# A change to a kernel

A Trainium2 kernel in raw Bass. Each change is traced through the code before it is run; then its result is given, and at the end why.

## The inputs

From the reference program:

~~~python
kernel_name = 'mk_seq_postln_d2_jaxref_r8_2be78f'
~~~

The reference program's inputs, by name, type and shape:

~~~text
L0_attn_x: float32 [1, 1024, 512]
L0_attn_A_log: float32 [512, 16]
L0_attn_D: float32 [512]
L0_attn_x_proj_w: float32 [48, 512]
L0_attn_dt_proj_w: float32 [512, 16]
L0_attn_dt_proj_b: float32 [512]
L0_ffn_W_gate: float16 [1792, 512]
L0_ffn_W_up: float16 [1792, 512]
L0_ffn_W_down: float16 [512, 1792]
L1_attn_wq: float32 [512, 512]
L1_attn_wk: float32 [512, 512]
L1_attn_wv: float32 [512, 512]
L1_attn_wo: float32 [512, 512]
L1_ffn_gate_qweight: int32 [64, 1376]
L1_ffn_gate_scales: float16 [4, 1376]
L1_ffn_gate_zeros: int32 [4, 172]
L1_ffn_up_qweight: int32 [64, 1376]
L1_ffn_up_scales: float16 [4, 1376]
L1_ffn_up_zeros: int32 [4, 172]
L1_ffn_down_qweight: int32 [172, 512]
L1_ffn_down_scales: float16 [11, 512]
L1_ffn_down_zeros: int32 [11, 64]
~~~

## The kernel

This version passes the check below. Parts that the changes do not touch are left out, as marked.

~~~python
import concourse.bass as bass
from concourse import mybir
from contextlib import ExitStack
import itertools
P = 128
T = 1024
TT = T // P
D = 512
DC = D // P
NS = 16
DTR = 16
F0 = 1792
# ... lines 13 to 16 left out
NH = 32
HD = D // NH
NP = NH // 2
GH = 4
NG = NH // GH
HALF = 512
# ... lines 23 to 31 left out
class Tally:
    def __init__(self, eng, sem):
        self.eng, self.sem, self.at = eng, sem, 0
    def done(self, ins):
        ins.then_inc(self.sem, 1)
        self.at = self.at + 1
        self.eng.wait_ge(self.sem, self.at)
    def loop(self, i, per):
        self.base = self.at
        self.at = self.base + i * per
    def end(self, passes, per):
        self.at = self.base + passes * per
def build(nc, x_fm, a_log, d_skip, xw, dtw, wg0, wu0, wd0, wq, wk, wv, wo,
# ... lines 45 to 49 left out
    ds = bass.ds
    ctx = ExitStack()
    with ctx:
# ... lines 53 to 57 left out
        def small(name, shape, dt=f32):
            return ctx.enter_context(nc.sbuf_tensor(name, shape, dt))
        def sem(name):
            return ctx.enter_context(nc.semaphore(name))
        ps = ctx.enter_context(nc.psum_tensor("ps", [P, 8, HALF], f32))
        def banks(a, n):
            return ps[:, a:a + n, :].rearrange("p b n -> p (b n)")
# ... lines 65 to 80 left out
        wd0_sb = view(186, M0 * D, f16).rearrange("p (m d) -> p m d", m=M0)
        xtok = view(16, TT * D, f32).rearrange("p (i d) -> p i d", i=TT)
# ... lines 83 to 88 left out
        wraw = view(0, 2 * DC * D, f32).rearrange("p (b c d) -> p b c d", b=2, c=DC)
        wsp = view(120, 4 * 2 * DC * D, f16).rearrange("p (w s c d) -> p w s c d", w=4, s=2, c=DC)
        ident_sb = small("ident_sb", [P, P])
        ident64 = small("ident64", [P, SUB], f16)
        b_tok = small("b_tok", [P, TT, NS], f16)
        c_dram = nc.dram_tensor("c_rows", [NS, T], f32, kind="Internal").ap()
        alog_sb = small("alog_sb", [P, DC, NS])
        negA = small("negA", [P, DC, NS])
        dskip_sb = small("dskip_sb", [P, DC])
        series_sb = small("series_sb", [P, 1])
        square_sb = small("square_sb", [P, 1])
        xw_sb = small("xw_sb", [P, DC, 2 * NS + DTR])
        dtw_sb = small("dtw_sb", [2 * NS + DTR + 1, D])
        xn = view(152, 2 * D, f32).rearrange("p (b d) -> p b d", b=2)
        st6 = small("st6", [P, 6])
        mv = small("mv", [P, 2, 2])
        eps_sb = small("eps_sb", [P, 1])
        sdev = small("sdev", [P, 2])
        rstd = small("rstd", [P, 2])
        shift = small("shift", [P, 2])
        tok_stack = view(0, 2 * NH * 64, f16).rearrange("p (w h d) -> p w h d", w=2, h=NH)
        rot_a = view(188, 2 * D, f32).rearrange("p (w h d) -> p w h d", w=2, h=NH)
        rot_b = view(192, 2 * D, f32).rearrange("p (w h d) -> p w h d", w=2, h=NH)
        q_st = view(48, NP * T, f16).rearrange("p (r t) -> p r t", r=NP)
        k_st = view(80, NP * T, f16).rearrange("p (r t) -> p r t", r=NP)
        v_tok = view(156, TT * D, f32).rearrange("p (i d) -> p i d", i=TT)
# ... lines 115 to 118 left out
        o_tok = view(32, TT * D, f32).rearrange("p (i d) -> p i d", i=TT)
# ... lines 120 to 128 left out
        cos_sb = small("cos_sb", [P, TT, HD])
        sin_sb = small("sin_sb", [P, TT, HD])
        mask_sb = view(156, 2 * P, f32).rearrange("p (s n) -> p s n", s=2)
        picks_sb = view(157, 2 * P, f32).rearrange("p (s n) -> p s n", s=2)
        mask_b = small("mask_b", [P, 2, P], bf16)
        picks_b = small("picks_b", [P, 2, P], bf16)
        b_parts = [x[:].rearrange("p s n -> p (s n)").bitcast(f32).rearrange("p (q n) -> p q n", q=TT) for x in (mask_b, picks_b)]
        ident_h = small("ident_h", [P, P], f16)
        skips = small("skips", [P, DC, SUB])
# ... lines 138 to 177 left out
        def exp_units(half, j):
            lo, hi = query_cols(half, j)
            return [(0, 1)] if 2 * (hi - lo) <= HALF else [(0,), (1,)]
# ... lines 181 to 185 left out
        START = {'s': 36, 'k': 0, 't': 1, 'o': -1, 'v': -2, 'n': 1}
        def attention_order():
            of_group = {
# ... lines 189 to 192 left out
                "t": [("turn", half) for half in range(2)],
                "o": [("out", half) for half in range(2)]}
            order = []
            for period in range(-2, NG + 2):
                taken = dict.fromkeys(of_group, 0)
                for letter in PATTERN:
                    steps = of_group[letter]
                    g, at = divmod(period * len(steps) + START[letter] + taken[letter], len(steps))
                    taken[letter] += 1
                    kind, half, *rest = steps[at]
# ... lines 203 to 206 left out
                        order.append(("keep", g, half))
            return order
        ORDER = attention_order()
        IN_RING = [step for step in ORDER if step[0] in ("search", "turn", "out")]
        RING_AT = {step: EARLY + n for n, step in enumerate(IN_RING)}
        def ring_bank(n):
            return n % 2 if n < EARLY else (n - EARLY) % RING
        NB = 2 * DC + DC
        w_words = [view(kb, NB * P, i32) for kb in (156, 162)]
        w_scales = [view(kb, NB * P, f16) for kb in (168, 171)]
        w_zeros = [view(kb, NB * P // PACK, i32) for kb in (180, 181)]
        w_nib = view(182, NB * P, i32)
        w_full = view(80, NB * P, f32)
        z_nib = view(196, NB * P // 2, f16).bitcast(u8)
        o_half = view(198, D, f16)
        gu = [view(kb, 2 * 2 * DC * P, f16).rearrange("p (s b n) -> p s b n", s=2, b=2 * DC) for kb in (56, 60)]
        wd1 = view(124, 2 * M1 * D, f16).rearrange("p (s m d) -> p s m d", s=2, m=M1)
        h1h = view(102, M1 * T, f16).rearrange("p (m t) -> p m t", m=M1)
        h1l = view(32, M1 * T, f16).rearrange("p (m t) -> p m t", m=M1)
        sg1 = view(0, 2 * T, f32).rearrange("p (b t) -> p b t", b=2)
        h132 = view(8, 2 * T, f32).rearrange("p (b t) -> p b t", b=2)
        shift_sb = small("shift_sb", [P, 1], i32)
        ld_shift = sem("ld_shift")
        ld_w1 = [sem("ld_w1_0"), sem("ld_w1_1")]
        w1_nib, w1_full, w1_scaled, w1_high, w1_low = (
# ... lines 232 to 237 stand in the diff
        warm_set = sem("warm_set")
        ld_wraw = [sem(f"ld_wraw{w}") for w in range(4)]
        consts_made = sem("consts_made")
        xp_done, dtin_done, negA_done = sem("xp_done"), sem("dtin_done"), sem("negA_done")
        dtl_done, z_abs, softlog, dt_done = sem("dtl_done"), sem("z_abs"), sem("softlog"), sem("dt_done")
        c_stored = sem("c_stored")
        def part_of(rows, k):
            return rows.rearrange("p (r k t) -> p k r t", r=2, k=2)[:, k]
        def whole(c):
            return c + 2
        c_loaded = [sem(f"c_loaded{n}") for n in range(NS)]
        b_kept, b_turned, b_high, diag_built, ident64_made = (
            sem("b_kept"), sem("b_turned"), sem("b_high"), sem("diag_built"), sem("ident64_made"))
        b_low, b_copied = sem("b_low"), sem("b_copied")
        diag_by_act, diag_by_pool = sem("diag_by_act"), sem("diag_by_pool")
        ACT_PIECES = {2: (6, 0), 3: (6, 1), 4: (8, 0), 5: (8, 1), 8: (11, 0), 9: (11, 1), 10: (14, 0), 11: (14, 1)}
        POOL_PIECES = {1: (7, 0), 3: (7, 1), 5: (12, 0), 7: (12, 1), 9: (15, 0), 11: (15, 1)}
        BUILT = {0: (2,), 1: (4,), 2: (5,), 4: (9,), 5: (10,), 6: (13,)}
        BY_DVE = [0, 1] + [n for later in BUILT.values() for n in later]
        BY_ACT = [n for n, e in ACT_PIECES.values() if e]
        BY_POOL = [3] + [n for n, e in POOL_PIECES.values() if e]
        skips_made, y_last = sem("skips_made"), sem("y_last")
        z_pos, dtx_done, dtx_turned, tok_high_done, tok_low_done = (
            sem("z_pos"), sem("dtx_done"), sem("dtx_turned"), sem("tok_high_done"), sem("tok_low_done"))
        dA_done, dbx_done, scan_done, hc_done = sem("dA_done"), sem("dbx_done"), sem("scan_done"), sem("hc_done")
        y_added, y_taken = sem("y_added"), sem("y_taken")
        POOL_SUMS = DC * NS - 2
        def squares(c):
            return dt_[:, c % 2, :] if c == 1 else banks(DT_BANK[c], 2)
        x_kept = sem("x_kept")
        ln_in, ln_taken, var_done, sdev_done, x_normed = sem("ln_in"), sem("ln_taken"), sem("var_done"), sem("sdev_done"), sem("x_normed")
# ... lines 269 to 279 left out
        dve_own, act_own = sem("dve_own"), sem("act_own")
        block = ctx.enter_context(nc.Block())
        @block.sync
        def _(sp):
# ... lines 284 to 286 left out
            for dst, src in ((dtw_sb[2 * NS:, :], dtw), (ident_sb[:], ident), (dskip_sb[:], d_skip),
                             (alog_sb[:], a_log.rearrange("(c p) n -> p c n", p=P))):
                sp.dma_start(dst, src).then_inc(ld_small, 16)
# ... lines 290 to 303 left out
            sp.wait_ge(ln_in, TT)
            for w, src in enumerate((wq, wk, wv, wo)):
                if w >= 2:
                    sp.wait_ge(w_low, w - 1)
                sp.dma_start(wraw[:, w % 2], src.rearrange("(c p) d -> p c d", p=P)).then_inc(ld_wraw[w], 16)
            for dst, src in ((cos_sb[:], cos.rearrange("(i p) d -> p i d", p=P)),
                             (sin_sb[:], sin.rearrange("(i p) d -> p i d", p=P))):
                sp.dma_start(dst, src).then_inc(ld_tab, 16)
# ... lines 312 to 315 left out
            def put_rows(g, half):
                sp.wait_ge(ring_read, RING_AT["turn", g, half] + 1)
# ... lines 318 to 320 left out
            def load_words(m, slot):
                sp.dma_start(w_words[slot][:], w1_q[ds(m, 1)].rearrange("m r n -> (m r) n")).then_inc(ld_w1[slot], 16)
                sp.dma_start(w_zeros[slot][:], w1_z[ds(m, 1), :].broadcast_to([P, NB * P // PACK])).then_inc(ld_w1[slot], 16)
            def load_scales(m, slot):
                sp.dma_start(w_scales[slot][:], w1_s[ds(m, 1), :].broadcast_to([P, NB * P])).then_inc(ld_w1[slot], 16)
# ... lines 326 to 338 left out
            with sp.Fori(1, M1 // 2) as k:
# ... lines 340 to 346 left out
            for t in range(TT):
                sp.wait_ge(x_normed, 3 * TT + t + 1)
# ... lines 349 to 352 left out
        def _(pe):
            pe.wait_ge(warm_set, 1)
            for _ in range(9):
                nc.tensor.matmul(banks(0, 1), warm[:, 0:P], warm[:], start=True, stop=True)
# ... lines 357 to 371 left out
            def dt_linear(c, halves=(0, 1)):
                for h in halves:
                    last = nc.tensor.matmul(banks(DT_BANK[c] + h, 1), dtw_sb[2 * NS:, c * P:(c + 1) * P],
# ... lines 375 to 443 left out
                        residual(c)
                    if n == LAG + 1 and c:
                        pe.wait_ge(y_taken, c)
                        residual(c)
                    for lag in SUM_LAGS[c > 0].get(n, (LAG,)):
                        if i >= lag:
                            add_y(i - lag)
            for n in range(NS - LAG, NS):
                add_y((DC - 1) * NS + n)
            def norm_stage(ln, make, turn=True, straight=False, between=None):
                def produce(t, u, first):
                    if not first:
                        pe.wait_ge(ln_taken if ln else x_normed, TT * max(ln - 1, 0) + t + 1 - len(LN_BANKS[ln]))
                    make(t, LN_BANKS[ln][t % 4] if ln == 0 else u).then_inc(ln_in, 1)
                def turn_tile(t, u, first):
                    pe.wait_ge(x_normed, TT * ln + t + 1)
                    if not first:
                        pe.wait_ge(xl_done, TT * ln + t - 1)
                    for c in range(DC):
                        last = nc.tensor.transpose(ps[:, 2 + u, c * P:(c + 1) * P], xn[:, u, c * P:(c + 1) * P], ident_sb[:])
                    last.then_inc(x_turned, 1)
                produce(0, 0, True)
                produce(1, 1, True)
                for t in range(2, TT if straight else 4):
                    produce(t, t % 2, ln == 0 and t < 4)
# ... lines 469 to 479 stand in the diff
                    turn_tile(TT - 2, 0, False)
                    turn_tile(TT - 1, 1, False)
            def turn_residual(t, u):
                for c in range(DC):
                    last = nc.tensor.transpose(ps[:, u, c * P:(c + 1) * P], xT[:, c, t * P:(t + 1) * P], ident_sb[:])
                return last
            def project(w, src_h, src_l, t, bank, signal):
                for c in range(DC):
                    for part, s in ((src_h, 0), (src_l, 0), (src_h, 1)):
                        last = nc.tensor.matmul(banks(bank, 1), part[:, c, ds(t * P, P)], wsp[:, w, s, c, :],
                                                start=(c == 0 and part is src_h and s == 0), stop=(c == DC - 1 and s == 1))
                return last.then_inc(signal, 1) if signal is not None else last
            def first_projections():
                pe.wait_ge(xl_done, TT + 1)
                pe.wait_ge(w_low, 4)
                project(0, xh, xl, 0, qkv_bank(0, 0), q_proj)
                project(1, xh, xl, 0, qkv_bank(0, 1), k_proj)
            def gate_up0(n, lo=0, hi=HALF):
                h, m = divmod(n, M0)
                gate, up = unit_banks(unit0_slot(n))
                before = unit0_before(n)
                for w, bank, free, signal in ((wg0_sb, gate, silu_done, gate_done), (wu0_sb, up, h_done, up_done)):
                    if before is not None:
                        pe.wait_ge(free, before + 1)
                    for c in range(DC):
                        for part in (xh, xl):
                            last = nc.tensor.matmul(banks(bank, 1)[:, lo:hi], w[:, c, m * P:(m + 1) * P], part[:, c, h * HALF + lo:h * HALF + hi],
                                                    start=(c == 0 and part is xh), stop=(c == DC - 1 and part is xl))
                    if hi == HALF:
                        last.then_inc(signal, 1)
            def turn_first(t):
                if t >= 4:
                    pe.wait_ge(x_normed, (1, 2, 5, 6)[t - 4])
                pe.wait_ge(y_taken, DC + t // 4)
                pe.wait_ge(y_last, 1 + t // 4)
                turn_residual(t, LN_BANKS[0][t]).then_inc(ln_in, 1)
            def turn_normed(t):
                pe.wait_ge(x_normed, t + 1)
# ... lines 518 to 548 left out
            def down0(t, u):
                for m in range(M0):
# ... lines 551 to 556 left out
                    for part in (hh, hl):
                        last = nc.tensor.matmul(banks(u, 1), part[:, m, ds(t * P, P)], wd0_sb[:, m, :],
# ... lines 559 to 563 left out
            turned = banks(6, 2).bitcast(f16)
# ... lines 565 to 578 left out
            def search(g, half, k, n):
                i, key, w, heads = SEARCH[half][k]
                bank = ring_slot(n)
                for at, (r, b) in enumerate(heads):
                    rows = slice(64 * b, 64 * b + 64)
                    dst = ps[:, bank, at * w:at * w + w]
# ... lines 585 to 621 left out
            def keys(g, half, j, pairs, e):
# ... lines 623 to 626 left out
                lo, hi = query_cols(half, j)
                for at, r in enumerate(pairs):
                    for b in range(2):
                        rows = slice(64 * b, 64 * b + 64)
                        last = nc.tensor.matmul(ps[:, 3 + 2 * (e % 2) + b, at * (hi - lo):(at + 1) * (hi - lo)],
                                                k_st[rows, 2 * g + r, j * P:(j + 1) * P], q_st[rows, 2 * g + r, lo:hi], start=True, stop=True)
                last.then_inc(st_full, 1)
            def values(g, half, j):
# ... lines 635 to 642 left out
                lo, hi = query_cols(half, j)
                for a in range(GH):
                    last = nc.tensor.matmul(ps[32 * a:32 * a + 32, 7, lo - HALF * half:HALF], v_ring[g % 2][:, j, a, :],
                                            p_t[n % 4][:, a, 0:hi - lo], start=(j == 0), stop=(j == 4 * half + 3))
                last.then_inc(pv_step, 1)
            def turn_out(g, half, n):
                pe.wait_ge(o_kept, 2 * g + half + 1)
                bank = ring_slot(n)
                for b in range(4):
                    i = 4 * half + b
                    last = nc.tensor.transpose(ps[:, bank, b * P:(b + 1) * P], o_raw[:, i * P:(i + 1) * P], ident_sb[:])
# ... lines 654 to 658 left out
            for kind, g, half, *at in ORDER:
                if kind == "keys":
                    keys(g, half, *at, e)
                    e += 1
                elif kind == "values":
                    values(g, half, *at)
                elif kind == "search":
                    search(g, half, *at, RING_AT[kind, g, half, *at])
                elif kind == "turn":
# ... lines 668 to 677 left out
            def second_out(t):
                pe.wait_ge(ol_done, t + 1 if t < 2 else TT)
                if t >= 4:
                    pe.wait_ge(ln_taken, TT + t - 3)
                project(3, oh, ol, t, LN_BANKS[2][t % 4], None).then_inc(ln_in, 1)
            def second_turn(t):
                pe.wait_ge(x_normed, 2 * TT + t + 1)
# ... lines 685 to 689 left out
            def gate_up1(m, u, halves=(0, 1), first=False, only=(0, 1), chunks=tuple(range(DC))):
                for w, bank, free, signal in ((0, 4 - 4 * u, silu1_done, gate1_done), (1, 6 - 4 * u, h1_done, up1_done)):
# ... lines 692 to 695 left out
                    for c in chunks:
                        for s, part in ((0, x3h), (0, x3l), (1, x3h)):
                            for h in halves:
                                last = nc.tensor.matmul(banks(bank + h, 1), gu[u][:, s, w * DC + c, :],
                                                        part[:, c, h * HALF:(h + 1) * HALF],
                                                        start=(c == 0 and s == 0 and part is x3h), stop=(c == DC - 1 and s == 1))
                    if halves != (0,):
                        last.then_inc(signal, 1)
            for t in range(4):
                second_out(t)
            for t in range(4):
                second_turn(t)
                second_out(t + 4)
            second_turn(4)
            pe.wait_ge(w1_low, 1)
            pe.wait_ge(xl_done, 2 * TT + TT // 2)
            gate_up1(0, 0, (0,), first=True, only=(0,))
            second_turn(5)
            second_turn(6)
            pe.wait_ge(ln_taken, TT + 7)
            gate_up1(0, 0, (0,), first=True, only=(1,), chunks=(0, 1))
            second_turn(7)
            gate_up1(0, 0, (0,), first=True, only=(1,), chunks=(2, 3))
            pe.wait_ge(xl_done, 3 * TT)
            gate_up1(0, 0, (1,), first=True)
            for m in range(1, 3):
                pe.wait_ge(w1_low, m + 1)
                gate_up1(m, m % 2, first=(m == 1))
            with pe.Fori(1, M1 // 2) as k:
# ... lines 725 to 736 stand in the diff
            pe.wait_ge(h1l_done, M1 - 1)
            norm_stage(3, down1, turn=False)
        @block.scalar
        def _(act):
            own = Tally(act, act_own)
            nc.scalar.preload_act_table_set("natural_log_exp_and_others")
            act.wait_ge(consts_made, 4)
            def keep_dt_in(k):
                act.wait_ge(xp_done, k + 1)
                nc.scalar.copy(part_of(dt_in[2 * NS:2 * NS + DTR, :], k),
                               ps[2 * NS:2 * NS + DTR, 6 + k, :].rearrange("p (r t) -> p r t", r=2)).then_inc(dtin_done, 1)
            def soft_first(k, part):
                e, d, small, log = (part_of(x, k) for x in (e_[:], dt_[:, 0, :], small_e[:], log_e[:]))
                if part == 0:
                    act.wait_ge(dtl_done, k + 1)
                    nc.scalar.activation(e, ps[:, DT_BANK[0] + k, :].rearrange("p (r t) -> p r t", r=2), ACT.Abs).then_inc(z_abs, 1)
                    act.wait_ge(z_abs, k + 1)
                    own.done(nc.scalar.activation(e, e, ACT.Exp, scale=-1.0))
                elif part == 1:
                    nc.scalar.activation(d, e, ACT.Square, bias=square_sb[:], scale=3.0 ** -0.5).then_inc(softlog, 1)
                else:
                    nc.scalar.activation(small, e, ACT.Relu, bias=series_sb[:], scale=-1.0).then_inc(softlog, 1)
                    nc.scalar.activation(log, e, ACT.Ln, bias=1.0).then_inc(softlog, 1)
            def soft_log(c, part):
                if part == 0:
                    act.wait_ge(dtl_done, whole(c))
                    act.wait_ge(dt_done, whole(c - 1))
                    nc.scalar.activation(e_[:], banks(DT_BANK[c], 2), ACT.Abs).then_inc(z_abs, 1)
                    act.wait_ge(z_abs, whole(c))
                    own.done(nc.scalar.activation(e_[:], e_[:], ACT.Exp, scale=-1.0))
                elif part == 1:
                    if c > 1:
                        act.wait_ge(z_pos, c)
                    nc.scalar.activation(squares(c), e_[:], ACT.Square, bias=square_sb[:], scale=3.0 ** -0.5).then_inc(softlog, 1)
                elif part == 4:
                    nc.scalar.activation(small_e[:], e_[:], ACT.Relu, bias=series_sb[:], scale=-1.0).then_inc(softlog, 1)
                elif part == 2:
                    nc.scalar.activation(log_e[:], e_[:], ACT.Ln, bias=1.0).then_inc(softlog, 1)
                else:
                    act.wait_ge(dtx_turned, whole(c - 1))
                    nc.scalar.activation(dtx[:], banks(DT_BANK[c], 2), ACT.Relu).then_inc(z_pos, 1)
            def tok_high(c):
                act.wait_ge(dtx_turned, whole(c))
                nc.scalar.copy(dtx_tok[c % 2][:, 0].rearrange("p q d -> p (q d)"), banks(TURN_BANK[c], 2)).then_inc(tok_high_done, 1)
# ... lines 781 to 786 left out
            def tok_high_first(k):
                act.wait_ge(dtx_turned, k + 1)
                nc.scalar.copy(dtx_tok[0][:, 0, 4 * k:4 * k + 4, :].rearrange("p q d -> p (q d)"), banks(TURN_BANK[0] + k, 1)).then_inc(tok_high_done, 1)
            keep_dt_in(0)
            act.wait_ge(ld_small, 4 * 16)
            own.done(nc.scalar.activation(negA[:], alog_sb[:], ACT.Exp))
# ... lines 793 to 802 left out
            for c in range(DC):
                act.wait_ge(dt_done, whole(c))
                def step(n):
# ... lines 806 to 808 left out
                    nc.scalar.activation(dA[i % 3][:], dt_[:, c % 2, :], ACT.Exp, scale=negA[:, c, n:n + 1]).then_inc(dA_done, 1)
                def diag_piece(n, e):
                    if n == BY_ACT[0] and e == 0:
                        act.wait_ge(b_copied, 2)
                    for q in range(TT):
                        last = nc.scalar.activation(diag[n][:, e, q, :], ident64[:], ACT.Identity, scale=b_parts[e][:, q, n:n + 1])
# ... lines 815 to 836 left out
            def norm_stage(ln, turn=True):
                def high(t, u):
                    act.wait_ge(x_turned, TT * ln + t + 1)
                    nc.scalar.copy(XH[ln][:, :, ds(t * P, P)], ps[:, 2 + u, :].rearrange("p (c t) -> p c t", c=DC)).then_inc(xh_done, 1)
                def root(t, u):
                    act.wait_ge(var_done, TT * ln + t + 1)
                    nc.scalar.activation(sdev[:, u:u + 1], mv[:, u, 1:2], ACT.Sqrt, bias=eps_sb[:]).then_inc(sdev_done, 1)
                root(0, 0)
                root(1, 1)
                with act.Fori(0, TT // 2 - 1) as k:
                    for u in range(2):
                        if turn:
                            high(2 * k + u, u)
                        root(2 * k + u + 2, u)
                if turn:
# ... lines 852 to 854 left out
            def first_root(t):
                act.wait_ge(var_done, t + 1)
                nc.scalar.activation(sdev[:, t % 2:t % 2 + 1], mv[:, t % 2, 1:2], ACT.Sqrt, bias=eps_sb[:]).then_inc(sdev_done, 1)
            def first_normalise(t):
                u = t % 2
                act.wait_ge(shift_made, t + 1)
                if t >= 2:
                    act.wait_ge(x_kept, t - 1)
                    act.wait_ge(x_turned, t - 1)
                nc.scalar.activation(xn[:, u, :], banks(LN_BANKS[0][t], 1), ACT.Identity, bias=shift[:, u:u + 1],
                                     scale=rstd[:, u:u + 1]).then_inc(x_normed, 1)
# ... lines 866 to 871 left out
            def gate_taken(n):
# ... lines 873 to 875 left out
                nc.scalar.activation(sg[:, n % 4, :], banks(unit_banks(unit0_slot(n))[0], 1), ACT.Silu).then_inc(silu_done, 1)
# ... lines 877 to 912 left out
            def keep_queries(t):
                act.wait_ge(q_turned, t + 1)
                nc.scalar.copy(q_st[:, :, ds(t * P, P)], banks(6, 2).bitcast(f16).rearrange("p (r t) -> p r t", r=NP)).then_inc(q_kept, 1)
            def stack(t, first):
# ... lines 917 to 924 left out
                nc.scalar.mul(v_tok[:, t, :], banks(qkv_bank(t, 2), 1), 1.0 / WS).then_inc(v_kept, 1)
# ... lines 926 to 931 left out
            def keep_out(g, half):
# ... lines 933 to 935 left out
                nc.scalar.copy(o_raw[:, half * HALF:(half + 1) * HALF], banks(7, 1)).then_inc(o_kept, 1)
            def exponentials(g, half, j, pairs, e):
# ... lines 938 to 941 left out
                lo, hi = query_cols(half, j)
                bank, w = 3 + 2 * (e % 2), hi - lo
                if len(pairs) == 1:
                    dst, src = p_t[n % 4][:, 2 * pairs[0]:2 * pairs[0] + 2, 0:w], ps[:, bank:bank + 2, 0:w]
                else:
                    dst = p_t[n % 4][:, :, 0:w].rearrange("p (r b) w -> p b r w", r=2)
                    src = ps[:, bank:bank + 2, 0:2 * w].rearrange("p b (r w) -> p b r w", r=2)
                nc.scalar.activation(dst, src, ACT.Exp, scale=float(HD) ** -0.5).then_inc(exp_done, 1)
            e = 0
            for kind, g, half, *at in ORDER:
                if kind == "keys":
                    exponentials(g, half, *at, e)
# ... lines 954 to 962 left out
            def weights_high(m, u, first=False):
# ... lines 964 to 967 left out
                nc.scalar.mul(wd1[:, 0, m, :], w_full[:, 2 * DC * P:], WS).then_inc(w1_high, 1)
            weights_high(1, 1, True)
            def second_root(t):
                act.wait_ge(var_done, 2 * TT + t + 1)
                nc.scalar.activation(sdev[:, t % 2:t % 2 + 1], mv[:, t % 2, 1:2], ACT.Sqrt, bias=eps_sb[:]).then_inc(sdev_done, 1)
            def second_normalise(t):
                u = t % 2
                act.wait_ge(shift_made, TT + t + 1)
                act.wait_ge(x_kept, 2 * TT + t - 1)
                if t >= 2:
                    act.wait_ge(x_turned, 2 * TT + t - 1)
                nc.scalar.activation(xn[:, u, :], xtok[:, t, :], ACT.Identity, bias=shift[:, u:u + 1],
                                     scale=rstd[:, u:u + 1]).then_inc(x_normed, 1)
# ... lines 981 to 995 left out
            def ffn1(m, u, first):
# ... lines 997 to 999 left out
                nc.scalar.activation(sg1[:, u, :], banks(4 - 4 * u, 2), ACT.Silu, scale=1.0 / WS).then_inc(silu1_done, 1)
# ... lines 1001 to 1005 left out
            with act.Fori(1, M1 // 2) as k:
# ... lines 1007 to 1010 left out
            norm_stage(3, turn=False)
        @block.gpsimd
        def _(pool):
            def diag_piece(n, e):
                mask64 = ident64[:].unsqueeze(1).broadcast_to([P, TT, SUB])
                ins = nc.gpsimd.tensor_tensor(diag[n][:, e], mask64, b_parts[e][:, :, n:n + 1].broadcast_to([P, TT, SUB]), ALU.mult)
# ... lines 1017 to 1021 left out
            for c in range(DC):
                for n in range(NS):
# ... lines 1024 to 1031 left out
                    nc.gpsimd.tensor_tensor(hC[i % 4][:], hst[i % 3][:], c_all[:, n, :], ALU.mult).then_inc(hc_done, 1)
                    if c == 0 and n in POOL_PIECES:
                        diag_piece(*POOL_PIECES[n])
            def keep(ln):
                with pool.Fori(0, TT // 2) as k:
                    for u in range(2):
                        pool.wait_ge(x_normed, TT * ln + 2 * k + u + 1)
                        nc.gpsimd.tensor_copy(xtok[:, 2 * k + u, :], xn[:, u, :]).then_inc(x_kept, 1)
# ... lines 1040 to 1049 left out
            def stack(t):
                for w in range(2):
                    pool.wait_ge(roped, 2 * t + w + 1)
                    nc.gpsimd.tensor_tensor(rot_a[:, w], rot_a[:, w], rot_b[:, w], ALU.add).then_inc(rope_summed, 1)
                for w in range(2):
                    pool.wait_ge(stack_high, 2 * t + w + 1)
                    at = 16 if w == 0 else 32
                    nc.gpsimd.tensor_tensor(tok_stack[:, w, :, at:at + HD], rot_a[:, w], tok_stack[:, w, :, 0:HD],
                                            ALU.subtract).then_inc(stack_low, 1)
            with pool.Fori(0, TT) as t:
# ... lines 1060 to 1076 left out
            for g in range(NG):
                for j in range(TT):
# ... lines 1079 to 1081 left out
                    if j == 3 and g == NG - 1:
                        pool.wait_ge(w1_full, 1)
                        nc.gpsimd.tensor_tensor(w_full[:], w_full[:], w_scales[0][:], ALU.mult).then_inc(w1_scaled, 1)
            pool.wait_ge(w1_full, 2)
            nc.gpsimd.tensor_tensor(w_full[:], w_full[:], w_scales[1][:], ALU.mult).then_inc(w1_scaled, 1)
            keep(2)
            with pool.Fori(1, M1 // 2) as k:
                for u in range(2):
                    pool.wait_ge(w1_full, 2 * k + u + 1)
                    nc.gpsimd.tensor_tensor(w_full[:], w_full[:], w_scales[u][:], ALU.mult).then_inc(w1_scaled, 1)
            pool.wait_ge(w1_full, M1)
            nc.gpsimd.tensor_tensor(w_full[:], w_full[:], w_scales[0][:], ALU.mult).then_inc(w1_scaled, 1)
        @block.vector
        def _(dve):
            own = Tally(dve, dve_own)
# ... lines 1097 to 1102 left out
            nc.vector.tensor_tensor(ident64[:], ident_sb[:, 0:SUB], ident_sb[:, SUB:P], ALU.add).then_inc(ident64_made, 1)
            nc.vector.tensor_scalar(dskip_sb[:], dskip_sb[:], 1.0, None, ALU.add).then_inc(consts_made, 1)
            dve.wait_ge(ident64_made, 1)
            dve.wait_ge(consts_made, 5)
            for c in range(DC):
                nc.vector.tensor_scalar(skips[:, c, :], ident64[:], dskip_sb[:, c:c + 1], None, ALU.mult).then_inc(skips_made, 1)
# ... lines 1109 to 1112 left out
            def first_dt(k, part):
                e, d, small, log = (part_of(x, k) for x in (e_[:], dt_[:, 0, :], small_e[:], log_e[:]))
                if part == 0:
                    dve.wait_ge(softlog, 3 * k + 1)
                    own.done(nc.vector.scalar_tensor_tensor(d, d, 13.0 / 16, e, ALU.add, ALU.mult))
                elif part == 1:
                    dve.wait_ge(softlog, 3 * k + 3)
                    own.done(nc.vector.copy_predicated(log, small.bitcast(mybir.dt.uint16), d))
                elif part == 2:
                    nc.vector.scalar_tensor_tensor(d, ps[:, DT_BANK[0] + k, :].rearrange("p (r t) -> p r t", r=2), 0.0, log,
                                                   ALU.max, ALU.add).then_inc(dt_done, 1)
                else:
                    dve.wait_ge(dt_done, k + 1)
                    at = lambda x: x.rearrange("p (r q t) -> p r q t", r=2, q=TT)[:, :, 4 * k:4 * k + 4, :]
                    nc.vector.tensor_tensor(dtx[:, k * HALF:(k + 1) * HALF].rearrange("p (q r t) -> p r q t", q=TT // 2, r=2),
                                            at(dt_[:, 0, :]), at(xT[:, 0, :]), ALU.mult).then_inc(dtx_done, 1)
# ... lines 1129 to 1137 left out
            def build_diag(n):
                mask64 = ident64[:].unsqueeze(1).broadcast_to([P, TT, SUB])
                nc.vector.tensor_tensor(diag[n][:, 0], mask64, b_all[:, :, n:n + 1].broadcast_to([P, TT, SUB]), ALU.mult)
                nc.vector.tensor_tensor(diag[n][:, 1], mask64, b_rest[:, :, n:n + 1].broadcast_to([P, TT, SUB]),
                                        ALU.mult).then_inc(diag_built, 1)
            def make_dt(c, part):
                d = dt_[:, c % 2, :]
                if part == 0:
                    dve.wait_ge(softlog, 3 * whole(c) - 2)
                    own.done(nc.vector.scalar_tensor_tensor(d, squares(c), 13.0 / 16, e_[:], ALU.add, ALU.mult))
                elif part == 1:
                    dve.wait_ge(softlog, 3 * whole(c))
                    own.done(nc.vector.copy_predicated(log_e[:], small_e[:].bitcast(mybir.dt.uint16), d))
                elif part == 2:
                    dve.wait_ge(z_pos, c)
                    nc.vector.tensor_tensor(d, dtx[:], log_e[:], ALU.add).then_inc(dt_done, 1)
                else:
                    dve.wait_ge(dt_done, whole(c))
                    nc.vector.tensor_tensor(dtx[:].rearrange("p (q r t) -> p r q t", q=TT, r=2), d.rearrange("p (r q t) -> p r q t", q=TT, r=2),
                                            xT[:, c, :].rearrange("p (r q t) -> p r q t", q=TT, r=2), ALU.mult).then_inc(dtx_done, 1)
            def scan(n, c):
# ... lines 1159 to 1163 left out
                nc.vector.tensor_tensor_scan(hst[i % 3][:], dA[i % 3][:], banks(2 * (i % 2), 2), 0.0, ALU.mult, ALU.add).then_inc(scan_done, 1)
            def take_last():
                dve.wait_ge(y_added, NS * DC)
                for h in range(2):
                    nc.vector.tensor_copy(xT[SUB:P, DC - 1, h * HALF:(h + 1) * HALF], ps[SUB * h:SUB * h + SUB, 7, :]).then_inc(y_last, 1)
            def last_products():
                for i in range(POOL_SUMS, DC * NS):
# ... lines 1171 to 1175 left out
                    nc.vector.tensor_tensor(hC[i % 4][:], hst[i % 3][:], c_all[:, n, :], ALU.mult).then_inc(hc_done, 1)
            def tok_low(c):
                dve.wait_ge(tok_high_done, whole(c))
                rest, high = (dtx_tok[c % 2][:, s].rearrange("p q d -> p (q d)") for s in (1, 0))
                nc.vector.tensor_tensor(rest, banks(TURN_BANK[c], 2), high, ALU.subtract).then_inc(tok_low_done, 1)
            def first_low(k):
                dve.wait_ge(tok_high_done, k + 1)
                rest, high = (dtx_tok[0][:, s, 4 * k:4 * k + 4, :].rearrange("p q d -> p (q d)") for s in (1, 0))
                nc.vector.tensor_tensor(rest, banks(TURN_BANK[0] + k, 1), high, ALU.subtract).then_inc(tok_low_done, 1)
# ... lines 1185 to 1206 left out
            take_last()
            def norm_stage(ln, scale, turn=True):
                def bank(t):
                    return banks(LN_BANKS[ln][t % len(LN_BANKS[ln])], 1)
                def take(t):
                    dve.wait_ge(ln_in, TT * ln + t + 1)
                    if scale is None:
                        return
                    dve.wait_ge(x_kept, TT * (ln - 1) + t + 1)
                    src = xtok[:, t, :]
                    if ln == 3:
                        nc.vector.tensor_scalar(o_half[:], bank(t), scale, None, ALU.mult).then_inc(ln_taken, 1)
                        dve.wait_ge(ln_taken, TT * (ln - 1) + t + 1)
                        own.done(nc.vector.tensor_tensor(src, src, o_half[:], ALU.add))
                    else:
                        nc.vector.scalar_tensor_tensor(src, bank(t), scale, src, ALU.mult, ALU.add).then_inc(ln_taken, 1)
                        dve.wait_ge(ln_taken, TT * (ln - 1) + t + 1)
                def stats(t):
                    return nc.vector.bn_stats(st6[:], bank(t) if scale is None else xtok[:, t, :])
                def variance(t, u):
                    nc.vector.bn_aggr(mv[:, u, :], st6[:]).then_inc(var_done, 1)
                    dve.wait_ge(var_done, TT * ln + t + 1)
                def root_taken(t, u):
                    dve.wait_ge(sdev_done, TT * ln + t + 1)
                    own.done(nc.vector.reciprocal(rstd[:, 0:1], sdev[:, u:u + 1]))
                def normalise(t, u):
                    if ln == 3 and t >= 2:
                        dve.wait_ge(out_stored[u], 16 * (t // 2))
                    elif ln or t >= 2:
                        dve.wait_ge(x_kept, TT * ln + t - 1)
                        if turn or t < 2:
                            dve.wait_ge(x_turned, TT * ln + t - 1)
                    src = bank(t) if scale is None else xtok[:, t, :]
                    nc.vector.tensor_scalar(xn[:, u, :], src, mv[:, u, 0:1], rstd[:, 0:1], ALU.subtract, ALU.mult).then_inc(x_normed, 1)
                def low(t, u):
                    dve.wait_ge(xh_done, TT * ln + t + 1)
                    nc.vector.tensor_tensor(XL[ln][:, :, ds(t * P, P)], ps[:, 2 + u, :].rearrange("p (c t) -> p c t", c=DC),
                                            XH[ln][:, :, ds(t * P, P)], ALU.subtract).then_inc(xl_done, 1)
# ... lines 1245 to 1251 stand in the diff
                        own.done(stats(t + 1))
                    if t:
                        dve.wait_ge(x_normed, TT * ln + t)
                    root_taken(t, u)
                    if more:
                        variance(t + 1, 1 - u)
                    normalise(t, u)
                    if turn and t:
# ... lines 1260 to 1265 stand in the diff
                own.done(nc.vector.bn_stats(st6[:], banks(LN_BANKS[0][t], 1)))
                if t >= 2:
                    dve.wait_ge(sdev_done, t - 1)
                nc.vector.bn_aggr(mv[:, t % 2, :], st6[:]).then_inc(var_done, 1)
                dve.wait_ge(var_done, t + 1)
            def first_shift(t):
                u = t % 2
                dve.wait_ge(sdev_done, t + 1)
                if t >= 2:
                    dve.wait_ge(x_normed, t - 1)
                own.done(nc.vector.reciprocal(rstd[:, u:u + 1], sdev[:, u:u + 1]))
                nc.vector.scalar_tensor_tensor(shift[:, u:u + 1], mv[:, u, 0:1], -1.0, rstd[:, u:u + 1], ALU.mult, ALU.mult).then_inc(shift_made, 1)
            def first_rest(t):
                dve.wait_ge(xh_done, t + 1)
                nc.vector.tensor_tensor(xl[:, :, t * P:(t + 1) * P], ps[:, 2 + t % 2, :].rearrange("p (c t) -> p c t", c=DC),
                                        xh[:, :, t * P:(t + 1) * P], ALU.subtract).then_inc(xl_done, 1)
            def product(n):
                dve.wait_ge(silu_done, n + 1)
                dve.wait_ge(up_done, n + 1)
                if n >= 4:
                    dve.wait_ge(hl_done, n - 3)
                nc.vector.tensor_tensor(h32[:, n % 4, :], sg[:, n % 4, :], banks(unit_banks(unit0_slot(n))[1], 1), ALU.mult).then_inc(h_done, 1)
            def product_rest(n):
                h, m = divmod(n, M0)
                dve.wait_ge(hh_done, n + 1)
                at = slice(h * HALF, (h + 1) * HALF)
                nc.vector.tensor_tensor(hl[:, m, at], h32[:, n % 4, :], hh[:, m, at], ALU.subtract).then_inc(hl_done, 1)
            def weight_low(w):
                dve.wait_ge(w_high, w + 1)
                nc.vector.scalar_tensor_tensor(wsp[:, w, 1], wraw[:, w % 2], WS, wsp[:, w, 0], ALU.mult, ALU.subtract).then_inc(w_low, 1)
# ... lines 1296 to 1323 left out
            def rope(w, t):
# ... lines 1325 to 1327 left out
                src = banks(qkv_bank(t, w), 1).rearrange("p (h d) -> p h d", h=NH)
                h2 = HD // 2
                tab = lambda x, a, b: x[:, t, a:b].unsqueeze(1).broadcast_to([P, NH, b - a])
                nc.vector.tensor_tensor(rot_a[:, w], src, tab(cos_sb, 0, HD), ALU.mult)
                nc.vector.tensor_tensor(rot_b[:, w, :, 0:h2], src[:, :, h2:HD], tab(sin_sb, 0, h2), ALU.mult)
                nc.vector.tensor_tensor(rot_b[:, w, :, h2:HD], src[:, :, 0:h2], tab(sin_sb, h2, HD), ALU.mult).then_inc(roped, 1)
            def keep_keys(t):
                dve.wait_ge(k_turned, t + 1)
                nc.vector.tensor_copy(k_st[:, :, ds(t * P, P)], banks(6, 2).bitcast(f16).rearrange("p (r t) -> p r t", r=NP)).then_inc(k_kept, 1)
# ... lines 1337 to 1360 left out
            def divide(g, half, n):
                dve.wait_ge(ring_full, n + 1)
                src = ps[:, ring_bank(n), :].rearrange("p (i a d) -> p i a d", i=4, a=GH)
                nc.vector.reciprocal(r_den[:].unsqueeze(3), src[:, :, :, HD:HD + 1]).then_inc(r_made, 1)
                dve.wait_ge(r_made, 2 * g + half + 1)
                nc.vector.tensor_tensor(o_tok[:, 4 * half:4 * half + 4, g * GH * HD:(g + 1) * GH * HD].rearrange("p i (a d) -> p i a d", a=GH),
                                        src[:, :, :, 0:HD], r_den[:].unsqueeze(3).broadcast_to([P, 4, GH, HD]),
                                        ALU.mult).then_inc(ring_read, 1)
# ... lines 1369 to 1380 left out
            def first_weights_high():
                dve.wait_ge(w1_scaled, 1)
                nc.vector.tensor_scalar(gu[0][:, 0], w_full[:, 0:2 * DC * P].rearrange("p (b n) -> p b n", n=P), WS, None, ALU.mult).then_inc(w1_high, 1)
                nc.vector.tensor_scalar(wd1[:, 0, 0, :], w_full[:, 2 * DC * P:], WS, None, ALU.mult).then_inc(w1_high, 1)
            def weights_low(m, u):
                dve.wait_ge(w1_high, 2 * m + 2)
                nc.vector.scalar_tensor_tensor(gu[u][:, 1].rearrange("p b n -> p (b n)"), w_full[:, 0:2 * DC * P], WS,
                                               gu[u][:, 0].rearrange("p b n -> p (b n)"), ALU.mult, ALU.subtract)
                nc.vector.scalar_tensor_tensor(wd1[:, 1, m, :], w_full[:, 2 * DC * P:], WS, wd1[:, 0, m, :],
                                               ALU.mult, ALU.subtract).then_inc(w1_low, 1)
                dve.wait_ge(w1_low, m + 1)
            for kind, g, half, *at in ORDER:
                if kind == "search":
                    maxima(half, *at, RING_AT[kind, g, half, *at])
                elif kind == "negate":
                    negate(g, half)
                elif kind == "turn":
# ... lines 1398 to 1416 left out
            def second_stats(t):
                src = xtok[:, t, :]
                dve.wait_ge(ln_in, 2 * TT + t + 1)
                dve.wait_ge(x_kept, TT + t + 1)
                nc.vector.scalar_tensor_tensor(src, banks(LN_BANKS[2][t % 4], 1), 1.0 / WS, src, ALU.mult, ALU.add).then_inc(ln_taken, 1)
                dve.wait_ge(ln_taken, TT + t + 1)
                own.done(nc.vector.bn_stats(st6[:], src))
                nc.vector.bn_aggr(mv[:, t % 2, :], st6[:]).then_inc(var_done, 1)
                dve.wait_ge(var_done, 2 * TT + t + 1)
            def second_shift(t):
                u = t % 2
                dve.wait_ge(sdev_done, 2 * TT + t + 1)
                dve.wait_ge(x_normed, 2 * TT + t - 1)
                own.done(nc.vector.reciprocal(rstd[:, u:u + 1], sdev[:, u:u + 1]))
                nc.vector.scalar_tensor_tensor(shift[:, u:u + 1], mv[:, u, 0:1], -1.0, rstd[:, u:u + 1], ALU.mult, ALU.mult).then_inc(shift_made, 1)
# ... lines 1432 to 1448 left out
            def ffn1(m, u, first):
# ... lines 1450 to 1453 left out
                nc.vector.scalar_tensor_tensor(h132[:, u, :], banks(6 - 4 * u, 2), 1.0 / WS, sg1[:, u, :], ALU.mult, ALU.mult).then_inc(h1_done, 1)
# ... lines 1455 to 1464 left out
            with dve.Fori(1, M1 // 2 - 1) as k:
# ... lines 1466 to 1477 left out
            norm_stage(3, 1.0 / WS, turn=False)
def kernel(**inputs):
# ... lines 1480 to 1491 left out
    def tiles(kind, rows):
        per = P if kind != "zeros" else P // PACK
        at = np.zeros((M1, rows, 3 * DC, per), get["L1_ffn_gate_" + kind].dtype)
        for i, name in enumerate(("gate", "up")):
            a = get[f"L1_ffn_{name}_{kind}"].reshape(DC, rows, -1)
            for m in range(M1):
                part = a[:, :, m * per:(m + 1) * per]
                at[m, :, i * DC:(i + 1) * DC, :part.shape[2]] = part.transpose(1, 0, 2)
        a = get["L1_ffn_down_" + kind]
        for m in range(M1):
            part = a[m * rows:(m + 1) * rows]
            at[m, :part.shape[0], 2 * DC:] = part.reshape(part.shape[0], DC, per)
        return at.reshape(M1, rows, -1)
# ... lines 1505 to 1521 left out
    args.append(nc.dram_tensor("out_0_dram", (1, T, D), mybir.dt.float32, kind="ExternalOutput").ap())
# ... lines 1523 to 1525 left out
~~~

## The check

Each version is built for the chip and then run in the instruction-level simulator with its race detector on. The run must end, and the outputs must be finite and agree with the reference within bounds. A version can fail by a data race, a semaphore race, a deadlock, NaN or inf, wrong values, a read of memory that it has not written, or a refusal by the build. The simulator fills memory that was never written with NaN and refuses most reads of bytes that still belong to an earlier tile. The race detector takes semaphore waits and drains, with what follows from them, as order. Queue order serves between TensorE's matmuls and transposes, except in the row-tile case below; on another engine it does not order a compute instruction's write after an earlier compute instruction's read, whatever the distance. It also counts as data races, when nothing orders them, two engines on one PSUM bank and 32-partition quadrant, reads included; two matmuls from different row tiles of one tiling mode into one bank and quadrant; and two Pool instructions in which different Q7 cores both read or both write the same 16 partitions, the cores being counted from each operand's start partition. A wait on an engine's compute instruction covers its earlier compute instructions. Most reads of SBUF or PSUM bytes last written under another tensor's name are refused, padding included.

## Change 1, to the kernel above

~~~diff
--- before.py
+++ after.py
@@ -232,6 +232,7 @@
             sem("w1_nib"), sem("w1_full"), sem("w1_scaled"), sem("w1_high"), sem("w1_low"))
         gate1_done, up1_done, silu1_done, h1_done, h1h_done, h1l_done = (
             sem("gate1_done"), sem("up1_done"), sem("silu1_done"), sem("h1_done"), sem("h1h_done"), sem("h1l_done"))
+        last_half, st12 = sem("last_half"), small("st12", [P, 12])
         out_stored = [sem("out_stored0"), sem("out_stored1")]
         ld_xw, ld_small, ld_w0 = sem("ld_xw"), sem("ld_small"), sem("ld_w0")
         ld_x = [[sem(f"ld_x{k}_{c}") for c in range(DC)] for k in range(2)]
@@ -469,11 +470,16 @@
                     if turn:
                         turn_tile(t - 2, t % 2, t < 4)
                 if not straight:
-                    with pe.Fori(2, TT // 2) as k:
+                    with pe.Fori(2, TT // 2 if turn else TT // 2 - 1) as k:
                         for u in range(2):
                             produce(2 * k + u, u, False)
                             if turn:
                                 turn_tile(2 * k + u - 2, u, False)
+                    if not turn:
+                        produce(TT - 2, 0, False)
+                        pe.wait_ge(ln_taken, TT * (ln - 1) + TT - 2)
+                        make(TT - 1, 1, 0, D // 2).then_inc(last_half, 1)
+                        make(TT - 1, 2, D // 2, D).then_inc(ln_in, 1)
                 if between is not None:
                     between()
                 if turn:
@@ -725,12 +731,12 @@
                 for v in range(2):
                     pe.wait_ge(w1_low, 2 * k + 2 + v)
                     gate_up1(2 * k + 1 + v, 1 - v)
-            def down1(t, u):
+            def down1(t, u, lo=0, hi=D):
                 for m in range(M1):
                     if isinstance(t, int) and t == 0 and m == M1 - 1:
                         pe.wait_ge(h1l_done, M1)
                     for part, s in ((h1h, 0), (h1l, 0), (h1h, 1)):
-                        last = nc.tensor.matmul(banks(u, 1), part[:, m, ds(t * P, P)], wd1[:, s, m, :],
+                        last = nc.tensor.matmul(banks(u, 1)[:, lo:hi], part[:, m, ds(t * P, P)], wd1[:, s, m, lo:hi],
                                                 start=(m == 0 and part is h1h and s == 0), stop=(m == M1 - 1 and s == 1))
                 return last
             pe.wait_ge(silu1_done, M1)
@@ -1245,7 +1251,14 @@
                 take(0)
                 own.done(stats(0))
                 variance(0, 0)
-                for t in range(TT):
+                def take_last(src_bank, lo, hi):
+                    dve.wait_ge(x_kept, TT * ln)
+                    src = xtok[:, TT - 1, lo:hi]
+                    own.done(nc.vector.tensor_scalar(o_half[:, lo:hi], banks(src_bank, 1)[:, lo:hi], scale, None, ALU.mult))
+                    own.done(nc.vector.tensor_tensor(src, src, o_half[:, lo:hi], ALU.add))
+                    at = 6 * lo // (hi - lo)
+                    own.done(nc.vector.bn_stats(st12[:, at:at + 6], src))
+                for t in range(TT if turn else TT - 2):
                     u, more = t % 2, t + 1 < TT
                     if more:
                         take(t + 1)
@@ -1260,6 +1273,19 @@
                         low(t - 1, 1 - u)
                     if t + 1 == TT and turn:
                         low(TT - 1, 1)
+                if not turn:
+                    dve.wait_ge(x_normed, TT * ln + TT - 2)
+                    root_taken(TT - 2, 0)
+                    normalise(TT - 2, 0)
+                    dve.wait_ge(last_half, 1)
+                    take_last(1, 0, D // 2)
+                    dve.wait_ge(ln_in, TT * ln + TT)
+                    take_last(2, D // 2, D)
+                    nc.vector.bn_aggr(mv[:, 1, :], st12[:]).then_inc(var_done, 1)
+                    dve.wait_ge(var_done, TT * ln + TT)
+                    dve.wait_ge(x_normed, TT * ln + TT - 1)
+                    root_taken(TT - 1, 1)
+                    normalise(TT - 1, 1)
             XH, XL = {0: xh, 1: xh}, {0: xl, 1: xl}
             def first_stats(t):
                 dve.wait_ge(ln_in, t + 1)
~~~

### Trace

1. Hunks in order.
- Setup: new semaphore `last_half` and new tensor `st12`, [P, 12] f32, 48 bytes a partition.
- PE `norm_stage`: with `turn` false the `Fori` ends one trip earlier. Tile 6 is produced into bank 0. Tile 7 is made as columns 0:256 in bank 1 (inc `last_half`) and columns 256:512 in bank 2 (inc `ln_in`).
- PE `down1`: gains `lo, hi`, slicing the PSUM output and `wd1`.
- DVE `norm_stage`: an inner `take_last(src_bank, lo, hi)` appears. The loop runs to `TT - 2` when `turn` is false.
- DVE tail: tiles 6 and 7 are finished by hand, using `o_half`, `xtok`, `st12`, `mv`, `rstd`, `xn`.

2. PE trips for ln = 3, TT = 8. `produce(0)` and `produce(1)` do not wait. `range(2, 4)` gives tiles 2 and 3. `pe.Fori(2, TT // 2 if turn else TT // 2 - 1)` is `Fori(2, 3)`, so k = 2 gives tiles 4 and 5. Then come 6 and 7, so every tile is made once. `ln_in` goes 24 + 7 after tile 6 and reaches 32 at the second half of tile 7, which is the total the old code gave.

3. Is bank 0 free for tile 6? `produce(6, 0, False)` waits for `ln_taken` at 16 + 7 - len(LN_BANKS[3]). The definition of `LN_BANKS` is left out; PE alternates banks 0 and 1 here, which fits length 2, hence 21. `take(4)`, the last reader of bank 0, brings `ln_taken` to 21. Closed on that length.

4. Is bank 1 free for the first half of tile 7? `pe.wait_ge(ln_taken, TT * (ln - 1) + TT - 2)` is 22, the count that `take(5)` raises with its `tensor_scalar` from bank 1. That read is finished. PE then writes bank 1 while DVE may be reading bank 0 for tile 6, which are different banks.

5. Who last touched bank 2? In `gate_up1` the banks are `4 - 4 * u` and `6 - 4 * u`, two halves each. u = 1 uses 0,1 for gate and 2,3 for up; u = 0 uses 4 to 7. The `Fori(1, M1 // 2)` body ends at m = 2k + 2, and `weights_high`/pool end on slot 0, so M1 is odd and the last m = M1 - 1 uses u = 0. The last user of bank 2 is m = M1 - 2, read by DVE in `nc.vector.scalar_tensor_tensor(h132[:, u, :], banks(6 - 4 * u, 2), ...)`. PE passes `pe.wait_ge(h1l_done, M1 - 1)` before the stage and `h1l_done, M1` inside tile 0. The increment of `h1l_done` stands in left-out lines. By its name and its use beside `h1h`, it follows the h132 product of its m. The later wait on `ln_taken` 22 settles the matter anyway: it is met by a DVE compute instruction issued after every `ffn1`, and a wait on an engine's compute instruction covers its earlier compute instructions. ScalarE's SiLU of gate banks never reads bank 2.

6. Could DVE and PE meet in one bank at the end? DVE reads bank 1 after `dve.wait_ge(last_half, 1)`, raised by the last matmul of that half. TensorE matmuls complete in program order, as the Trainium skill's TensorE page states, so the whole half has landed. PE is then in bank 2. DVE reads bank 2 after `dve.wait_ge(ln_in, TT * ln + TT)` = 32, after PE's last matmul. The split over two banks removes the conflict.

7. Accumulation bits: each half opens with `start` at m = 0, h1h, s = 0. The PSUM page says this clears the bits of the whole bank, but no other group is open in bank 1 or 2, and bank 1's old tile 5 was already taken. Columns 256:512 of bank 1 and 0:256 of bank 2 are never read as tile 7: `take_last(1, 0, D // 2)` and `take_last(2, D // 2, D)` match the written ranges.

8. DVE loop, t = 0: takes and stats tile 1, roots 0, variance 1, normalises 0. Middle t = 3: `take(4)`, x_normed wait 27, variance(4, 0), normalise(3, 1). Last t = 5: `take(6)` waits `ln_in` 31, which PE's tile 6 gives without needing any later take; `variance(6, 0)` raises `var_done` to 31; `normalise(5, 1)` raises `x_normed` to 30. No take is missing: tiles 0 to 6 here, tile 7 in the tail.

9. Tail, tile 6. The wait for `x_normed` 30 covers the reader of `rstd[:, 0:1]` before `root_taken(6, 0)` rewrites it. `sdev_done` 31 comes from ScalarE's `root(6, 0)`, met by `var_done` 31. `normalise(6, 0)` waits `out_stored[0]` at 48, three stores (0, 2, 4), before writing xn slot 0. `x_normed` becomes 31.

10. `take_last` hazards. `x_kept` at 24 matches what the old `take(7)` awaited, 16 + 8. `o_half` was last read by the add of `take(6)`, closed by `own.done`. Scale into `o_half`, add into `src`, and `bn_stats` each carry `own.done`, so every same-engine read-after-write has a wait; the Trainium skill's VectorE page warns that the drain alone would not suffice. The second half uses other columns.

11. `at = 6 * lo // (hi - lo)`: 0 // 256 = 0, and 1536 // 256 = 6. Both six-wide parts of `st12` are written before `bn_aggr(mv[:, 1, :], st12[:])`, so no unwritten byte is read. Does combining two records give the right statistics? Both cover 256 elements, so the combination is the row's mean and variance whether or not counts weigh in, provided the between-group means are merged, which is the aggregation's purpose. The Trainium skill does not say how wide its input may be.

12. `mv[:, 1, :]` reuse: earlier readers are `normalise(5, 1)`, awaited by `x_normed` 30, and ScalarE's `root(5, 1)`, awaited by `sdev_done` 30. `var_done` reaches 32; ScalarE's loop `k = 2, u = 1` calls `root(7, 1)`, which waits exactly 32 and raises `sdev_done` to 32. It overwrites `sdev[:, 1:2]`, whose reader was tile 5's reciprocal, closed by `own.done` and ordered through `var_done`.

13. `dve.wait_ge(x_normed, TT * ln + TT - 1)` = 31 protects `rstd` from tile 6's normalise. `normalise(7, 1)` awaits `out_stored[1]` at 48 (stores of 1, 3, 5) and reads the full `xtok[:, 7, :]`, both halves done. `x_normed` ends at 32, as SP's loop asks.

14. Removed increment: `ln_taken` now stops at 23. PE's largest wait at ln = 3 is 22, and no printed line asks for 24. SP's output loop uses `x_normed`.

15. Names and legality. The inner `take_last` is local to `norm_stage`, so the earlier argument-free `take_last()` still means the outer one. The matmul moves 256 f16 columns into half a bank; VectorE has one PSUM input in each operation. `turn` true keeps the old paths. The 48-byte growth and one semaphore are small, and the space total cannot be formed because allocations are left out.

16. Weighing: the riskiest new access is PE's write to bank 2, and `pe.wait_ge(ln_taken, TT * (ln - 1) + TT - 2)` together with the `h1l_done` waits closes it. The remaining doubts are the twelve-wide `bn_aggr` and the unseen space total. No race, stuck wait or stale byte was found, so the forecast is that the version passes.

Verdict before the run: it passes the check (chance of passing: 88 in 100).

### Result

The version passed the check. It also gave the right result on a Trainium2 chip.

## Why change 1 passed

A near version failed with a data race:

~~~text
PsumBankConflict: PSUM bank conflict (core 0): DVE READ(ps) and the earlier PE WRITE(ps) both use PSUM bank 1, partitions 0-31, and nothing orders them: the earlier instruction is PE instruction #7504 and engine DVE is only synchronized with PE instructions through #7481.
Prior Instruction I-8928 :  PE Matmult out=[dt.float32@ps_set+768:[[4096, 128], [1, 256]]] in=[dt.float16@arena_set+67328:[[102400, 128], [1, 256]], dt.float16@arena_set+24448:[[102400, 128], [1, 128]]] start_tensor_calc=False stop_tensor_calc=False tile_size=(128, 128) tile_position=(0, 0) 
[cut]
~~~

From that version to this one:

~~~diff
--- before.py
+++ after.py
@@ -480,5 +480,5 @@
                         pe.wait_ge(ln_taken, TT * (ln - 1) + TT - 2)
                         make(TT - 1, 1, 0, D // 2).then_inc(last_half, 1)
-                        make(TT - 1, 1, D // 2, D).then_inc(ln_in, 1)
+                        make(TT - 1, 2, D // 2, D).then_inc(ln_in, 1)
                 if between is not None:
                     between()
@@ -1252,8 +1252,8 @@
                 own.done(stats(0))
                 variance(0, 0)
-                def take_last(lo, hi):
+                def take_last(src_bank, lo, hi):
                     dve.wait_ge(x_kept, TT * ln)
                     src = xtok[:, TT - 1, lo:hi]
-                    own.done(nc.vector.tensor_scalar(o_half[:, lo:hi], bank(TT - 1)[:, lo:hi], scale, None, ALU.mult))
+                    own.done(nc.vector.tensor_scalar(o_half[:, lo:hi], banks(src_bank, 1)[:, lo:hi], scale, None, ALU.mult))
                     own.done(nc.vector.tensor_tensor(src, src, o_half[:, lo:hi], ALU.add))
                     at = 6 * lo // (hi - lo)
@@ -1279,7 +1279,7 @@
                     normalise(TT - 2, 0)
                     dve.wait_ge(last_half, 1)
-                    take_last(0, D // 2)
+                    take_last(1, 0, D // 2)
                     dve.wait_ge(ln_in, TT * ln + TT)
-                    take_last(D // 2, D)
+                    take_last(2, D // 2, D)
                     nc.vector.bn_aggr(mv[:, 1, :], st12[:]).then_inc(var_done, 1)
                     dve.wait_ge(var_done, TT * ln + TT)
~~~

The place most easily broken is tile 7, now handed over in two halves: DVE evacuates columns 0:256 while PE still multiplies 256:512. `make(TT - 1, 2, D // 2, D)` keeps that safe by putting the second half in bank 2, with `take_last(1, 0, D // 2)` and `take_last(2, D // 2, D)` reading to match.

In the near version the second half went to bank 1. The message's PE write at `ps_set+768`, 256 wide, is 512 + 256: columns 256:512 of bank 1. DVE's read of the first half waits only for `last_half`, raised before those matmuls, so nothing orders the pair. That the read is the `tensor_scalar` in `take_last(0, D // 2)` is likely; the message does not name it. The deciding rule stands in the message and on the PSUM page: two engines conflict by bank and quadrant, whichever columns they touch.

Bank 2 is free by then. Its last matmul use is the up output of m = M1 - 2, read by DVE in `ffn1`, and PE passes `pe.wait_ge(ln_taken, TT * (ln - 1) + TT - 2)`, 22, raised by a later DVE instruction. Bank 1's tile 5 was read at the same 22. DVE reads bank 2 only after `ln_in` 32.

The trace in hindsight. Step 6 decided it: after `last_half` PE is in bank 2 while DVE reads bank 1, and `ln_in` 32 follows PE's last matmul. The near version's failure is that meeting in one bank. Recounted: `ln_taken` 21, 22 and a final 23, `var_done` and `sdev_done` 32, `out_stored` 48, `at` 0 and 6 all agree with the code. Step 3 rested on a guessed length for the left-out `LN_BANKS`, and step 5 partly on the left-out increment of `h1l_done`, though its `ln_taken` argument holds without it. The run settles step 16's two doubts, the twelve-wide `bn_aggr` and the space, and the chip result agrees with the values.

To carry over. When a PSUM tile is split so that VectorE reads one part while TensorE still writes the other, check that the parts lie in different banks (or quadrants), since disjoint columns of one bank still collide, and that the new bank's last reader is behind a wait.
